# A change to a kernel

A Trainium2 kernel in Tile for eight cores. Each change is traced through the code before it is run; then its result is given, and at the end why.

## The inputs

From the reference program:

~~~python
kernel_name = 'mk_vit_tower_cls_d1_tok_img768_r4_6aee12'
~~~

The reference program's inputs, by name, type and shape, before any split over the cores:

~~~text
x: bfloat16 [64, 3, 224, 224]
cls_tok: bfloat16 [1, 1, 192]
L0_tok_ln1_g: bfloat16 [768]
L0_tok_ln1_b: bfloat16 [768]
L0_tok_W_proj: bfloat16 [768, 192]
L0_tok_b_proj: bfloat16 [192]
L0_tok_ln2_g: bfloat16 [192]
L0_tok_ln2_b: bfloat16 [192]
L0_tok_pos_embedding: bfloat16 [1, 197, 192]
L0_tok_cls_token: bfloat16 [1, 1, 192]
L0_attn_qkv_w: bfloat16 [2304, 192]
L0_attn_proj_w: bfloat16 [192, 768]
L0_attn_proj_b: bfloat16 [192]
L0_attn_tab_kv: bfloat16 [30, 64]
L0_attn_tab_kh: bfloat16 [30, 64]
L0_attn_tab_vv: bfloat16 [30, 64]
L0_attn_tab_vh: bfloat16 [30, 64]
L0_ffn_w_fc_sh: bfloat16 [192, 192]
L0_ffn_w_proj_sh: bfloat16 [192, 192]
L0_ffn_w1: bfloat16 [8, 192, 192]
L0_ffn_w2: bfloat16 [8, 192, 192]
L0_ffn_router_w: bfloat16 [8, 192]
L0_ffn_balance_bias: bfloat16 [8]
~~~

## The kernel

This version passes the check below.

~~~python
import numpy as np
import ml_dtypes
import concourse.bass as bass
import concourse.tile as tile
from concourse import mybir
BF = mybir.dt.bfloat16
FH = mybir.dt.float16
F32 = mybir.dt.float32
I32 = mybir.dt.int32
U32 = mybir.dt.uint32
ALU = mybir.AluOpType
ACT = mybir.ActivationFunctionType
AX = mybir.AxisListType
EPS = 1e-5
NI = 8
N = 198
T = NI * N
D = 192
H = 12
QT = 99
SCALE = 0.125
def input_shard_spec():
    return {"x": (("core_a", "core_b", "hbm"), None, None, None)}
def _consts():
    ident = np.eye(128, dtype=np.float32)
    t = np.arange(N)
    r = t - 1
    oh = np.zeros((29, N), np.float32)
    for a in range(15):
        oh[a] = (r // 14 == a) & (t >= 1)
    for a in range(14):
        oh[15 + a] = (r % 14 == a) & (t >= 1)
    ohv = np.concatenate([oh, np.ones((1, N), np.float32)], 0)
    return ident, oh, ohv.T.copy()
def kernel(tc, ins, outs):
    nc = tc.nc
    out = outs[0]
    bf = ml_dtypes.bfloat16
    ident_np, oh_np, ohv_np = _consts()
    ident_d = nc.inline_tensor(ident_np.astype(bf), name="c_ident")
    oh_d = nc.inline_tensor(np.concatenate([np.tile(oh_np, (1, 24)), np.zeros((35, 24 * N), np.float32)]).astype(bf), name="c_oh")
    zero_d = nc.inline_tensor(np.zeros((35, 9504), bf), name="c_zero")
    ohv_d = nc.inline_tensor(np.ascontiguousarray(np.broadcast_to(
        ohv_np.reshape(2, QT, 1, 30).transpose(1, 0, 2, 3), (QT, 2, H, 30))).reshape(QT, -1).astype(bf), name="c_ohv")
    iota_d = nc.inline_tensor(np.arange(8, dtype=np.float32).reshape(1, 8), name="c_iota")
    A = lambda name: ins[name][:]
    x = ins["x"][:]
    with tc.sbuf_pool(name="persist", bufs=1) as pp, \
            tc.tile_pool(name="dram", bufs=1, space=bass.MemoryType.DRAM) as dp, \
            tc.psum_pool(name="ps", bufs=1) as psp:
        def bank(shape, dt=F32):
            return psp.tile(shape, dt, tag="m", bufs=4, name="m")
        def bank2():
            return psp.tile([128, 2, 512], F32, tag="s", bufs=2, name="s")
        ident = pp.tile([128, 128], BF, name="ident")
        identh = pp.tile([128, 128], FH, name="identh")
        xT = pp.tile([128, 2, T], FH, name="xT")
        bigA = pp.tile([128, 10752], BF, name="bigA")
        bigB = pp.tile([112, 11520], BF, name="bigB")
        bigC = pp.tile([128, 6336], BF, name="bigC")
        OT = bigA[:, 0:6 * T].rearrange("p (t n) -> p t n", t=6)
        OTb = bigC[0:90].rearrange("p (t n) -> p t n", t=4)
        UT = pp.tile([128, 2, 2, 2, 180], BF, name="UT")
        Zt = bigB[0:90].rearrange("p (a g s d) -> p a g s d", a=2, g=2, s=15)
        pT = pp.tile([128, 6, D], BF, name="pT")
        w1s = pp.tile([96, 2, 8 * D], BF, name="w1s")
        wsh = pp.tile([96, 2, 256], BF, name="wsh")
        w2s = pp.tile([128, 12, D], BF, name="w2s")
        w2sh = pp.tile([128, 2, D], BF, name="w2sh")
        rwT = pp.tile([96, 2, 8], BF, name="rwT")
        idc = pp.tile([97, 2, 96], BF, name="idc")
        bb8 = pp.tile([QT, 8], BF, name="bb8")
        iota = pp.tile([QT, 8], F32, name="iota")
        ones = pp.tile([128, 128], BF, name="ones")
        nc.vector.memset(ones[:], 1.0)
        rl_all = pp.tile([QT, 16, 12], F32, name="rl_all")
        epst = pp.tile([128, 1], F32, name="epst")
        nc.vector.memset(epst[:], EPS)
        nc.scalar.preload_act_table_set("natural_log_exp_and_others")
        def rstd(dst, mv):
            np_ = dst.shape[0]
            nc.scalar.activation(dst, mv, ACT.Ln, bias=epst[0:np_])
            nc.scalar.activation(dst, dst, ACT.Exp, scale=-0.5)
        Bd = [dp.tile([15, H, T], BF, name=f"Bd{i}") for i in range(2)]
        Zd = [dp.tile([H, 30, D], BF, name=f"Zd{i}") for i in range(2)]
        h0D = dp.tile([NI, N, D], F32, name="h0D")
        cD = dp.tile([4, 8, 396], BF, name="cD")
        pb_pool = tc.sbuf_pool(name="pb", bufs=1)
        pbp = pb_pool.__enter__()
        wT = pbp.tile([128, 2, 2304], BF, name="wT")
        QQ = pbp.tile([128, 2 * H * 396], BF, name="QQ")
        Qs = [QQ[:, i * H * 396:(i + 1) * H * 396].rearrange("p (h n) -> p h n", h=H) for i in range(2)]
        Ks = [pbp.tile([128, H, 396], BF, name=f"K{i}") for i in range(2)]
        VV = pbp.tile([128, 3 * 2 * H * 94], BF, name="VV")
        Pt = [pbp.tile([128, 2, 396], BF, name=f"P{i}") for i in range(4)]
        Vs = [VV[:, i * 2 * H * 94:(i + 1) * 2 * H * 94].rearrange("p (t h d) -> p t h d", t=2, h=H) for i in range(3)]
        with tc.sbuf_pool(name="pa", bufs=1) as pa:
            img = bigA[0:112].rearrange("p (c f) -> p c f", c=3)
            W = bigC[:, 3456:4608].rearrange("p (a c d) -> p a c d", a=2, c=3)
            g1 = pa.tile([128, 2, 3], BF, name="g1")
            b1 = pa.tile([128, 2, 3], BF, name="b1")
            bp = pa.tile([1, D], BF, name="bp")
            def load_img(c):
                nc.sync.dma_start(out=img[:, c], in_=x[:, c].rearrange("b (h p) w -> b h (p w)", h=14))
            load_img(0)
            nc.scalar.dma_start(out=ident[:], in_=ident_d[:])
            nc.sync.dma_start(out=W, in_=A("L0_tok_W_proj").rearrange("(a f c) d -> f a c d", a=2, c=3))
            nc.scalar.dma_start(out=g1[:], in_=A("L0_tok_ln1_g").rearrange("(a f c) -> f a c", a=2, c=3))
            nc.scalar.dma_start(out=b1[:], in_=A("L0_tok_ln1_b").rearrange("(a f c) -> f a c", a=2, c=3))
            nc.gpsimd.dma_start(out=bp[:], in_=A("L0_tok_b_proj").unsqueeze(0))
            load_img(1)
            load_img(2)
            b2 = pa.tile([112, D], BF, name="b2")
            nc.gpsimd.dma_start(out=b2[:], in_=A("L0_tok_ln2_b").partition_broadcast(112))
            g2 = pa.tile([112, D], BF, name="g2")
            nc.gpsimd.dma_start(out=g2[:], in_=A("L0_tok_ln2_g").partition_broadcast(112))
            pos = A("L0_tok_pos_embedding")
            cls = pa.tile([2, D], BF, name="cls")
            nc.gpsimd.dma_start(out=cls[0:1], in_=A("cls_tok")[0])
            nc.gpsimd.dma_start(out=cls[1:2], in_=A("L0_tok_cls_token")[0])
            cadd = pa.tile([2, D], BF, name="cadd")
            nc.vector.memset(cadd[:], 0.0)
            nc.gpsimd.dma_start(out=cadd[1:2], in_=pos[0, 0:1, :])
            tabs = pa.tile([60, 2, 64], BF, name="tabs")
            tabv = pa.tile([60, 2, 64], BF, name="tabv")
            for dst, kv, kh in ((tabs, "L0_attn_tab_kv", "L0_attn_tab_kh"), (tabv, "L0_attn_tab_vv", "L0_attn_tab_vh")):
                nc.gpsimd.dma_start(out=dst[0:30, 0], in_=A(kv))
                nc.gpsimd.dma_start(out=dst[30:60, 0], in_=A(kh))
            t0 = pa.tile([96, 2, 64], BF, name="t0")
            nc.gpsimd.dma_start(out=t0[:, 0], in_=A("L0_attn_tab_vv")[0].partition_broadcast(96))
            nc.gpsimd.dma_start(out=t0[:, 1], in_=A("L0_attn_tab_vh")[0].partition_broadcast(96))
            pb = pa.tile([96, 2], BF, name="pb")
            nc.gpsimd.dma_start(out=pb[:], in_=A("L0_attn_proj_b").rearrange("(k p) -> p k", p=96))
            rwn = pa.tile([8, D], BF, name="rwn")
            nc.gpsimd.dma_start(out=rwn[:], in_=A("L0_ffn_router_w")[:, :])
            nc.gpsimd.dma_start(out=bb8[:], in_=A("L0_ffn_balance_bias").partition_broadcast(QT))
            nc.gpsimd.dma_start(out=iota[:], in_=iota_d[0].partition_broadcast(QT))
            posb = pa.tile([112, 14, D], BF, name="posb")
            nc.sync.dma_start(
                out=posb[:], in_=pos[0, 1:197, :].rearrange("(h w) d -> h (w d)", h=14).unsqueeze(0).to_broadcast([NI, 14, 14 * D]))
            qkvn = bigC[:, 0:3456].rearrange("p (t c) -> p t c", t=18)
            qv = A("L0_attn_qkv_w").rearrange("(t p) c -> p t c", p=128)
            for q in range(3):
                nc.sync.dma_start(out=qkvn[:, q * 6:q * 6 + 6], in_=qv[:, q * 6:q * 6 + 6])
            pwn = bigC[0:96, 4608:6144].rearrange("p (k e) -> p k e", k=2)
            nc.sync.dma_start(out=pwn, in_=A("L0_attn_proj_w").rearrange("(k p) e -> p k e", p=96))
            ohv = pa.tile([QT, 2, H, 30], BF, name="ohv")
            nc.sync.dma_start(out=ohv[:].rearrange("p t h a -> p (t h a)"), in_=ohv_d[:, :])
            nc.sync.dma_start(out=xT[96:128].bitcast(BF).rearrange("p k n -> p (k n)"), in_=zero_d[0:32, 0:2 * T])
            nc.sync.dma_start(out=wT[96:128].rearrange("p k n -> p (k n)"), in_=zero_d[0:32, 0:4608])
            for i in range(2):
                nc.sync.dma_start(out=Ks[i][64:128].rearrange("p h n -> p (h n)"), in_=oh_d[:, :])
            nc.vector.memset(wsh[:], 0.0)
            nc.vector.memset(w2sh[64:128, 1], 0.0)
            nc.vector.memset(UT[96:128], 0.0)
            for k in range(2):
                nc.sync.dma_start(out=w1s[:, k].rearrange("p (e h) -> p e h", e=8),
                                  in_=A("L0_ffn_w1").rearrange("e (k p) h -> k p e h", p=96)[k])
            nc.sync.dma_start(out=wsh[:, :, 0:D], in_=A("L0_ffn_w_fc_sh").rearrange("(k p) h -> p k h", p=96))
            nc.sync.dma_start(out=w2s[:], in_=A("L0_ffn_w2").rearrange("e h c -> (e h) c").rearrange("(m p) c -> p m c", p=128))
            nc.sync.dma_start(out=w2sh[:, 0], in_=A("L0_ffn_w_proj_sh")[0:128, :])
            nc.sync.dma_start(out=w2sh[0:64, 1], in_=A("L0_ffn_w_proj_sh")[128:192, :])
            jj = [(a, c) for c in range(3) for a in range(2)]
            Wg = pa.tile([128, 6, D], F32, name="Wg")
            Wgb = pa.tile([128, 6, D], FH, name="Wgb")
            Wc = pa.tile([128, 6, D + 1], FH, name="Wc")
            onesh = pa.tile([128, 128], FH, name="onesh")
            nc.vector.tensor_copy(onesh[:], ones[:])
            nc.gpsimd.memset(Wc[:, :, D:D + 1], 1.0)
            imv = img.rearrange("p c (y w q) -> p c w y q", y=16, q=16)
            imr = bigB[:, 0:10752].rearrange("p (w c f) -> p w c f", w=14, c=3)
            nc.vector.tensor_copy(imr[:, :, 0].rearrange("p w (y q) -> p w y q", q=16), imv[:, 0])
            nc.vector.tensor_copy(identh[:], ident[:])
            nc.vector.tensor_copy(imr[:, :, 1].rearrange("p w (y q) -> p w y q", q=16), imv[:, 1])
            nc.vector.tensor_copy(imr[:, :, 2].rearrange("p w (y q) -> p w y q", q=16), imv[:, 2])
            for j, (a, c) in enumerate(jj):
                nc.vector.tensor_scalar(Wg[:, j], W[:, a, c], g1[:, a, c:c + 1], None, ALU.mult)
            nc.scalar.copy(Wgb[:], Wg[:])
            bW = pa.tile([112, D], F32, name="bW")
            def fold():
                ps = bank([128, 512])
                for j in range(6):
                    nc.tensor.matmul(ps[:, 0:D], onesh[:], Wgb[:, j], start=j == 0, stop=j == 5)
                for j, (a, c) in enumerate(jj):
                    nc.tensor.matmul(ps[0:112, D:2 * D], b1[:, a, c:c + 1].to_broadcast([128, 112]), W[:, a, c], start=j == 0, stop=False)
                nc.tensor.matmul(ps[0:112, D:2 * D], ones[0:1, 0:112], bp[:], start=False, stop=True)
                nc.vector.tensor_copy(bW[:], ps[0:112, D:2 * D])
                for j in range(6):
                    nc.vector.scalar_tensor_tensor(Wc[:, j, 0:D], ps[:, 0:D], -1.0 / 768, Wg[:, j], ALU.mult, ALU.add)
            imf = imr.rearrange("p w c f -> p w (c f)")
            st1 = pa.tile([112, 14, 2, 6], F32, name="st1")
            mv1 = pa.tile([112, 14, 2], F32, name="mv1")
            Y = VV[0:112, 0:5376].bitcast(F32).rearrange("p (w d) -> p w d", w=14)
            st2 = pa.tile([112, 14, 6], F32, name="st2")
            mv2 = pa.tile([112, 14, 2], F32, name="mv2")
            st3 = pa.tile([112, 14, 6], F32, name="st3")
            mv3 = pa.tile([112, 14, 2], F32, name="mv3")
            rs1 = pa.tile([112, 14], F32, name="rs1")
            rs2 = pa.tile([112, 14], F32, name="rs2")
            rs3 = pa.tile([112, 14], F32, name="rs3")
            nm = pa.tile([112, 14], F32, name="nm")
            sq = pa.tile([112, 14], F32, name="sq")
            sx = pa.tile([112, 14], F32, name="sx")
            junk = pa.tile([112, 768], BF, name="junk")
            posf = QQ[0:112, 0:5376].bitcast(F32).rearrange("p (w d) -> p w d", w=14)
            xl = QQ[0:112, 5376:8064].bitcast(FH).rearrange("p (w d) -> p w d", w=14)
            nc.gpsimd.tensor_tensor(posf, posb[:], b2[:].unsqueeze(1).to_broadcast([112, 14, D]), ALU.add)
            for i in range(4):
                nc.gpsimd.memset(Pt[i][96:128], 0.0)
            xf_ = xT[:].rearrange("p k (i t) -> p k i t", i=NI)
            xv_ = xT[0:96].rearrange("p k (i t) -> p k i t", i=NI)
            groups = ((0, 4), (4, 8), (8, 12), (12, 14))
            pyvs = {}
            last = {}
            def after(f):
                with tc.issue_after(last["v"].ins), tc.issue_after(last["p"].ins):
                    f()
            def s1(g):
                w0, w1_ = groups[g]
                nw = w1_ - w0
                na = (1, 1, 3, 2)[g]
                py = bank2()
                pyv = pyvs[g] = py[0:112].rearrange("p a (b f) -> p (a b) f", b=2)
                xws = []
                def tr(w):
                    pt = bank([128, 6, 112], BF)
                    for j, (a, c) in enumerate(jj):
                        nc.tensor.transpose(pt[:, j], imr[:, w, c, a * 128:(a + 1) * 128], ident[0:112, 0:112])
                    xw = pa.tile([128, 6, 112], BF, name="xw", bufs=4)
                    nc.scalar.copy(xw[:], pt[:])
                    xws.append(xw)
                def mm(w):
                    for j in range(6):
                        last["p"] = nc.tensor.matmul(pyv[:, w - w0, 0:D + 1], xws[w - w0][:, j], Wc[:, j], start=j == 0, stop=j == 5)
                    if w - w0 >= na:
                        for a in range(2):
                            nc.vector.bn_stats(st1[:, w, a], imf[:, w, a * 384:(a + 1) * 384])
                        nc.vector.bn_aggr(mv1[:, w], st1[:, w].rearrange("p a s -> p (a s)"))
                    else:
                        nc.scalar.activation(junk[:], imf[:, w], ACT.Square, accum_out=sq[:, w:w + 1])
                tr(w0)
                tr(w0 + 1)
                if g == 0:
                    tr(w0 + 2)
                    tr(w0 + 3)
                    fold()
                for w in range(w0, w1_):
                    if g and w + 2 < w1_:
                        tr(w + 2)
                    mm(w)
                wa = slice(w0, w0 + na)
                nc.vector.tensor_scalar(sx[:, wa], pyv[:, 0:na, D], 1.0 / 768, None, ALU.mult)
                nc.vector.tensor_tensor(sx[:, wa], sx[:, wa], sx[:, wa], ALU.mult)
                last["v"] = nc.vector.scalar_tensor_tensor(mv1[:, wa, 1], sq[:, wa], 1.0 / 768, sx[:, wa], ALU.mult, ALU.subtract)
                rstd(rs1[:, w0:w1_], mv1[:, w0:w1_, 1])
            def s2(g):
                w0, w1_ = groups[g]
                ws = slice(w0, w1_)
                for w in range(w0, w1_):
                    nc.vector.scalar_tensor_tensor(Y[:, w], pyvs[g][:, w - w0, 0:D], rs1[:, w:w + 1], bW[:], ALU.mult, ALU.add)
                    nc.vector.bn_stats(st2[:, w], Y[:, w])
                    nc.vector.bn_aggr(mv2[:, w], st2[:, w])
                rstd(rs2[:, ws], mv2[:, ws, 1])
                if g < 2:
                    last["v"] = nc.vector.scalar_tensor_tensor(nm[:, ws], mv2[:, ws, 0], -1.0, rs2[:, ws], ALU.mult, ALU.mult)
                    for w in range(w0, w1_):
                        nc.scalar.activation(Y[:, w], Y[:, w], ACT.Identity, scale=rs2[:, w:w + 1], bias=nm[:, w:w + 1])
                    nc.gpsimd.tensor_tensor(Y[:, ws], Y[:, ws], g2[:].unsqueeze(1).to_broadcast([112, w1_ - w0, D]), ALU.mult)
                    nc.gpsimd.tensor_tensor(Y[:, ws], Y[:, ws], posf[:, ws], ALU.add)
                else:
                    for w in range(w0, w1_):
                        nc.vector.scalar_tensor_tensor(Y[:, w], Y[:, w], mv2[:, w, 0:1], g2[:], ALU.subtract, ALU.mult)
                        last["v"] = nc.vector.scalar_tensor_tensor(Y[:, w], Y[:, w], rs2[:, w:w + 1], posf[:, w], ALU.mult, ALU.add)
            def s3(g):
                w0, w1_ = groups[g]
                nw = w1_ - w0
                ws = slice(w0, w1_)
                for w in range(w0, w1_):
                    nc.vector.bn_stats(st3[:, w], Y[:, w])
                    nc.vector.bn_aggr(mv3[:, w], st3[:, w])
                rstd(rs3[:, ws], mv3[:, ws, 1])
                last["v"] = nc.vector.scalar_tensor_tensor(nm[:, ws], mv3[:, ws, 0], -1.0, rs3[:, ws], ALU.mult, ALU.mult)
                for w in range(w0, w1_):
                    nc.scalar.activation(xl[:, w], Y[:, w], ACT.Identity, scale=rs3[:, w:w + 1], bias=nm[:, w:w + 1])
            def s4(g):
                w0, w1_ = groups[g]
                nw = w1_ - w0
                ws = slice(w0, w1_)
                for k in range(2):
                    pt = bank([128, 4, 112], FH)
                    for w in range(w0, w1_):
                        nc.tensor.transpose(pt[0:96, w - w0], xl[:, w, k * 96:(k + 1) * 96], identh[0:112, 0:112])
                    for b in range(2):
                        o = xv_[:, k, b * 4:b * 4 + 4, 2:198].rearrange("p i (h w) -> p i h w", w=14)[:, :, :, ws]
                        s_ = pt[0:96, 0:nw].rearrange("p w (i h) -> p i h w", i=NI)[:, b * 4:b * 4 + 4]
                        nc.scalar.copy(o, s_)
            def prep_cls():
                cf = pa.tile([2, D], F32, name="cf")
                cb = pa.tile([2, D], FH, name="cb")
                cs = pa.tile([2, 6], F32, name="cs")
                cm = pa.tile([2, 2], F32, name="cm")
                cr = pa.tile([2, 1], F32, name="cr")
                nc.vector.tensor_tensor(cf[:], cls[:], cadd[:], ALU.add)
                nc.sync.dma_start(out=h0D[:, 0:2].rearrange("i t d -> t i d"), in_=cf[:].unsqueeze(1).to_broadcast([2, NI, D]))
                nc.vector.bn_stats(cs[:], cf[:])
                nc.vector.bn_aggr(cm[:], cs[:])
                rstd(cr[:], cm[:, 1:2])
                nc.vector.tensor_scalar(cb[:], cf[:], cm[:, 0:1], cr[:], ALU.subtract, ALU.mult)
                return cb
            def prep_cls2(cb):
                pc = bank([128, 2, 2], FH)
                for k in range(2):
                    nc.tensor.transpose(pc[0:96, k], cb[:, k * 96:(k + 1) * 96], identh[0:2, 0:2])
                for k in range(2):
                    nc.vector.tensor_copy(xv_[:, k, :, 0:2], pc[0:96, k].unsqueeze(1).to_broadcast([96, NI, 2]))
            def prep_w(k, q):
                def f():
                    pt = bank([128, 6, 128], BF)
                    for t in range(6):
                        nc.tensor.transpose(pt[0:96, t], qkvn[:, q * 6 + t, k * 96:(k + 1) * 96], ident[:])
                    (nc.vector.tensor_copy if k else nc.scalar.copy)(wT[0:96, k, q * 768:(q + 1) * 768], pt[0:96].rearrange("p t f -> p (t f)"))
                return f
            tabT = []
            def prep_tab():
                for s, tb in enumerate((tabs, tabv)):
                    nc.vector.tensor_copy(tb[:, 1], tb[:, 0])
                    pt = bank([128, 64], BF)
                    nc.tensor.transpose(pt[:, 0:60], tb[:].rearrange("p a b -> p (a b)"), ident[0:60, 0:60])
                    bd = pa.tile([128, 2, 60], BF, name=f"bd{s}")
                    nc.gpsimd.memset(bd[:], 0.0)
                    tz = pa.tile([128, 2], F32, name=f"tz{s}")
                    nc.vector.tensor_copy(tz[:], pt[:, 0:60].rearrange("p (a r) -> p a r", a=2)[:, :, 0])
                    for hh in range(2):
                        pr = slice(hh * 64, hh * 64 + 64)
                        for a in range(2):
                            nc.vector.tensor_scalar(bd[pr, hh, a * 30:(a + 1) * 30], pt[pr, a * 30:(a + 1) * 30],
                                                    tz[pr, a:a + 1], None, ALU.subtract)
                    tabT.append(bd)
            def prep_u(k, g):
                def f():
                    pu = bank([128, 3, 2, 60])
                    for t in range(3):
                        nc.tensor.matmul(pu[0:96, t].rearrange("p a r -> p (a r)"), qkvn[:, g * 3 + t, k * 96:(k + 1) * 96],
                                         tabT[0][:].rearrange("p a r -> p (a r)"), start=True, stop=True)
                    for a in range(2):
                        (nc.scalar.copy if a else nc.vector.tensor_copy)(
                            UT[0:96, k, a, g].rearrange("p (r h) -> p h r", h=6),
                            pu[0:96].rearrange("p t e r -> p (t e) r")[:, :, a * 30:(a + 1) * 30])
                return f
            def prep_p():
                for t2 in range(2):
                    pt = bank([128, 3, 2, 96], BF)
                    for t in range(3):
                        for k in range(2):
                            nc.tensor.transpose(pt[:, t, k], pwn[:, k, (t2 * 3 + t) * 128:(t2 * 3 + t + 1) * 128], ident[0:96, 0:96])
                    nc.vector.tensor_copy(pT[:, t2 * 3:t2 * 3 + 3], pt[:].rearrange("p t k c -> p t (k c)"))
            zs = pa.tile([120, 6, D], BF, name="zs")
            def prep_z():
                for t2 in range(3):
                    pz = bank([128, 2, D])
                    for e in range(2):
                        nc.tensor.matmul(pz[0:120, e], tabT[1][:].rearrange("p a r -> p (a r)"), pT[:, t2 * 2 + e], start=True, stop=True)
                    (nc.scalar.copy if t2 % 2 else nc.vector.tensor_copy)(zs[:, t2 * 2:t2 * 2 + 2], pz[0:120])
                for hh in range(2):
                    for a in range(2):
                        nc.sync.dma_start(
                            out=Zd[a][:].rearrange("(t e) r c -> r e t c", e=2)[:, hh],
                            in_=zs[hh * 60 + a * 30: hh * 60 + a * 30 + 30])
            def prep_r():
                pr8 = bank([128, 2, 8], BF)
                for k in range(2):
                    nc.tensor.transpose(pr8[0:96, k], rwn[:, k * 96:(k + 1) * 96], ident[0:8, 0:8])
                nc.vector.tensor_copy(rwT[:], pr8[0:96])
            def prep_c():
                ps_ = pa.tile([96, 2, 64], F32, name="ps_")
                for k in range(2):
                    nc.vector.tensor_reduce(ps_[:, k], pwn[:, k].rearrange("p (h d) -> p d h", d=64), axis=AX.X, op=ALU.add)
                tsum = pa.tile([96, 64], F32, name="tsum")
                nc.vector.tensor_tensor(tsum[:], t0[:, 0], t0[:, 1], ALU.add)
                nc.vector.tensor_tensor(ps_[:], ps_[:], tsum[:].unsqueeze(1).to_broadcast([96, 2, 64]), ALU.mult)
                cst = pa.tile([96, 2], F32, name="cst")
                csb = pa.tile([96, 2, 97], BF, name="csb")
                nc.vector.tensor_reduce(cst[:], ps_[:], axis=AX.X, op=ALU.add)
                nc.vector.tensor_tensor(cst[:], cst[:], pb[:], ALU.add)
                nc.vector.tensor_copy(csb[:, :, 0:96], ident[0:96, 0:96].unsqueeze(1).to_broadcast([96, 2, 96]))
                nc.vector.tensor_copy(csb[:, :, 96], cst[:])
                pt = bank([128, 2, 96], BF)
                for k in range(2):
                    nc.tensor.transpose(pt[0:97, k], csb[:, k], ident[0:96, 0:96])
                nc.vector.tensor_copy(idc[:], pt[0:97])
            Bs = pa.tile([90, 2, 2, T], BF, name="Bs")
            nc.gpsimd.memset(Bs[:].rearrange("p a g (i t) -> p (a g) i t", i=NI)[:, :, :, 0:1], 0.0)
            def uw(a, g, k, c0):
                return UT[:, k, a, g, (15 - c0) * 6:(15 - c0) * 6 + (15 - a) * 6]
            def bias(a, g, c0s, ev):
                na = (15 - a) * 6
                bv = Bs[:, a, g].rearrange("p (i t) -> p i t", i=NI)
                pq = bank([128, 4, NI, 14])
                nq = len(c0s)
                for gi, c0 in enumerate(c0s):
                    for k in range(2):
                        if a == 0:
                            rhs = xf_[:, k, :, 1 + c0 * 14:15 + c0 * 14]
                        else:
                            rhs = xf_[:, k, :, 1:197].rearrange("p i (j c) -> p i j c", c=14)[:, :, :, c0]
                        nc.tensor.matmul(pq[0:na, gi], uw(a, g, k, c0), rhs, start=k == 0, stop=k == 1)
                if a == 0:
                    dst = bv[0:na, :, 1 + c0s[0] * 14:1 + c0s[0] * 14 + nq * 14].rearrange("p i (c j) -> p i c j", j=14)
                    src = pq[0:na, 0:nq].rearrange("p c i j -> p i c j")
                else:
                    step = c0s[1] - c0s[0]
                    dst = bv[0:na, :, 1:197].rearrange("p i (j c) -> p i j c", c=14)[:, :, :, c0s[0]:c0s[-1] + 1:step]
                    src = pq[0:na, 0:nq].rearrange("p c i j -> p i j c")
                ev(dst, src)
            def bias_last(a, g):
                na = (15 - a) * 6
                bv = Bs[:, a, g].rearrange("p (i t) -> p i t", i=NI)
                pq = bank([128, NI])
                c0 = 14 if a == 0 else 0
                for k in range(2):
                    nc.tensor.matmul(pq[0:na], uw(a, g, k, c0), xf_[:, k, :, 197], start=k == 0, stop=k == 1)
                nc.vector.tensor_copy(bv[0:na, :, 197], pq[0:na])
                nc.sync.dma_start(out=Bd[a][0:15 - a, g * 6:(g + 1) * 6], in_=Bs[0:na, a, g])
            def bias1(q):
                c0s = ((1, 2, 3, 4), (5, 6, 7, 8), (9, 10, 11, 12), (0, 13))[q]
                for g in range(2):
                    bias(1, g, c0s, (nc.vector.tensor_copy, nc.scalar.copy)[g])
            s1(0)
            s1(1)
            after(prep_tab)
            after(prep_w(0, 0))
            after(prep_w(1, 0))
            s2(0)
            s1(2)
            after(prep_u(0, 0))
            after(prep_u(1, 0))
            s2(1)
            with tc.issue_after(last["v"].ins):
                s3(0)
            with tc.issue_after(last["v"].ins):
                cb = prep_cls()
            after(prep_w(0, 1))
            after(prep_w(1, 1))
            s1(3)
            after(prep_u(0, 1))
            after(prep_u(1, 1))
            s4(0)
            s2(2)
            with tc.issue_after(last["v"].ins):
                s3(1)
            after(prep_w(0, 2))
            after(prep_w(1, 2))
            s2(3)
            s4(1)
            bias1(0)
            s3(2)
            after(prep_p)
            after(lambda: prep_cls2(cb))
            s4(2)
            bias1(1)
            s3(3)
            after(prep_z)
            after(prep_r)
            s4(3)
            nc.sync.dma_start(out=h0D[:, 2:198].rearrange("i (h w) d -> i h (w d)", w=14), in_=Y.rearrange("p w d -> p (w d)"))
            nc.sync.dma_start(out=QQ[93:128], in_=zero_d[:, :])
            nc.sync.dma_start(out=VV[99:128], in_=zero_d[0:29, 0:6768])
            for i in range(3):
                nc.gpsimd.tensor_copy(Vs[i][0:QT, :, :, 64:94], ohv[:])
            for g in range(2):
                for q in range(4):
                    bias(0, g, tuple(range(q * 4, min(q * 4 + 4, 14))), (nc.vector.tensor_copy, nc.scalar.copy)[q % 2])
                bias_last(0, g)
            bias1(2)
            bias1(3)
            bias_last(1, 0)
            bias_last(1, 1)
            after(prep_c)
        pz_pool = tc.sbuf_pool(name="pz", bufs=1, side="right")
        pz = pz_pool.__enter__()
        bT = [pz.tile([97, 2, T], BF, name=f"bT{a}") for a in range(2)]
        cnt = pz.tile([QT, 4], F32, name="cnt")
        cntb = pz.tile([QT, 1], BF, name="cntb")
        good = pz.tile([QT, 2, 192], F32, name="good")
        okf = pz.tile([1, 1], I32, name="okf")
        nc.gpsimd.memset(bT[0][96:97], 1.0)
        for a in range(2):
            nc.gpsimd.memset(bT[a][0:96].rearrange("p k (i t) -> p k i t", i=NI)[:, :, :, 0:1], 0.0)
        def bias_rows(pr):
            cols = slice(pr * 396, (pr + 1) * 396)
            nc.sync.dma_start(out=Qs[pr % 2][64:79], in_=Bd[0][:, :, cols])
            nc.sync.dma_start(out=Qs[pr % 2][79:93], in_=Bd[1][0:14, :, cols])
        def qk(pr, j):
            cols = slice(pr * 396, (pr + 1) * 396)
            m = (j // 2) + 6 * (j % 2)
            pm = bank([128, 512])
            for k in range(2):
                nc.tensor.matmul(pm[:, 0:396], wT[:, k, m * 128:(m + 1) * 128], xT[:, k, cols], start=k == 0, stop=k == 1)
            dst = (Qs if m < 6 else Ks)[pr % 2]
            jh = (m % 6) * 2
            nc.vector.tensor_copy(dst[0:64, jh], pm[0:64, 0:396])
            nc.scalar.copy(dst[0:64, jh + 1], pm[64:128, 0:396])
        def val(im, i):
            kt, vh = divmod(i, 2)
            t0_ = im * N + kt * QT
            pv = bank([128, 6, 64])
            for k in range(2):
                nc.tensor.matmul(pv[0:QT].rearrange("p h d -> p (h d)"), xT[:, k, t0_:t0_ + QT],
                                 wT[:, k, 1536 + vh * 384:1536 + (vh + 1) * 384], start=k == 0, stop=k == 1)
            (nc.vector.tensor_copy if vh else nc.scalar.copy)(Vs[im % 3][0:QT, kt, vh * 6:(vh + 1) * 6, 0:64], pv[0:QT])
        Ps = {}
        Oms = [pbp.tile([QT, 2, 768], BF, name=f"Om{i}") for i in range(2)]
        Obs = [pbp.tile([QT, 2, 2, 30, 6], BF, name=f"Ob{i}") for i in range(2)]
        def scores(n):
            im, hp = divmod(n, 6)
            pr, e = divmod(im, 2)
            Q, K = Qs[pr % 2], Ks[pr % 2]
            S = bank2()
            for s in range(2):
                for kt in range(2):
                    nc.tensor.matmul(S[0:QT, s, kt * N:(kt + 1) * N],
                                     K[:, hp * 2 + s, e * N + kt * QT:e * N + (kt + 1) * QT],
                                     Q[:, hp * 2 + s, e * N:(e + 1) * N], start=True, stop=True)
            P = Ps[n] = Pt[n % 4]
            nc.scalar.activation(P[0:QT], S[0:QT, :, 0:396], ACT.Exp, scale=SCALE)
        def values(n):
            im, hp = divmod(n, 6)
            V, P = Vs[im % 3], Ps[n]
            Om, Ob = Oms[im % 2], Obs[im % 2]
            po = bank([128, 2, 2, 94])
            for qt in range(2):
                for s in range(2):
                    for kt in range(2):
                        nc.tensor.matmul(po[0:QT, qt, s], P[:, s, kt * N + qt * QT:kt * N + (qt + 1) * QT],
                                         V[:, kt, hp * 2 + s, :], start=kt == 0, stop=kt == 1)
            rl = rl_all[:, im * 2:im * 2 + 2, hp * 2:hp * 2 + 2]
            nc.vector.reciprocal(rl, po[0:QT, :, :, 93])
            nc.vector.tensor_tensor(
                Om[:, :, hp * 128:(hp + 1) * 128].rearrange("p q (h d) -> p q h d", d=64), po[0:QT, :, :, 0:64],
                rl.unsqueeze(3).to_broadcast([QT, 2, 2, 64]), ALU.mult)
            g, h6 = divmod(hp * 2, 6)
            nc.vector.tensor_tensor(
                Ob[:, :, g, :, h6:h6 + 2].rearrange("p q a h -> p q h a"), po[0:QT, :, :, 64:94],
                rl.unsqueeze(3).to_broadcast([QT, 2, 2, 30]), ALU.mult)
        def flip(im, qt):
            Om, Ob = Oms[im % 2], Obs[im % 2]
            tok = slice(im * N + qt * QT, im * N + (qt + 1) * QT)
            pt = bank([128, 10, 100], BF)
            for t in range(6):
                nc.tensor.transpose(pt[:, t, 0:QT], Om[:, qt, t * 128:(t + 1) * 128], ident[0:QT, 0:QT])
            for a in range(2):
                for g in range(2):
                    nc.tensor.transpose(pt[0:90, 6 + a * 2 + g, 0:QT],
                                        Ob[:, qt, g, a * 15:a * 15 + 15].rearrange("p a h -> p (a h)"), ident[0:QT, 0:QT])
            (nc.vector.tensor_copy if qt else nc.scalar.copy)(OT[:, :, tok], pt[:, 0:6, 0:QT])
            (nc.scalar.copy if qt else nc.vector.tensor_copy)(OTb[:, :, tok], pt[0:90, 6:10, 0:QT])
        bias_rows(0)
        with tc.manual_schedule(engines={mybir.EngineType.PE}):
            for a in range(2):
                for g in range(2):
                    na = 15 - a
                    zd = Zd[a][:]
                    src = bass.AP(zd.tensor, zd.offset + (g * 6 * 30 + 1 + a) * D, [[D, na], [30 * D, 6], [1, na * D]])
                    zt = nc.sync.dma_start(out=Zt[0:na * 6, a, g, 0:na].rearrange("p s c -> p (s c)"), in_=src)
                    tc.keep_in_program_order(zt)
            for j in range(12):
                qk(0, j)
            for i in range(4):
                val(0, i)
            scores(0)
            for n in range(48):
                im, hp = divmod(n, 6)
                if n % 12 == 0 and n < 36:
                    bias_rows(n // 12 + 1)
                if n < 47:
                    scores(n + 1)
                if n < 36:
                    qk(n // 12 + 1, n % 12)
                if im < 7 and hp < 4:
                    val(im + 1, hp)
                if im and hp in (1, 2):
                    flip(im - 1, hp - 1)
                values(n)
            flip(7, 0)
            flip(7, 1)
        def value_bias():
            for a in range(2):
                na = (15 - a) * 6
                bv = bT[a][0:96].rearrange("p k (i t) -> p k i t", i=NI)
                for mh in range(2):
                    mc = slice(mh * 96, (mh + 1) * 96)
                    def zw(c0, g):
                        return Zt[0:na, a, g, 14 - a - c0, mc]
                    def ot(g):
                        return OTb[0:na, a * 2 + g].rearrange("p (i t) -> p i t", i=NI)
                    for q in range(4):
                        nq = 4 if q < 3 else 2
                        pq = bank([128, 4, NI, 14])
                        for gi in range(nq):
                            c0 = q * 4 + gi
                            for g in range(2):
                                if a == 0:
                                    rhs = ot(g)[:, :, 1 + c0 * 14:15 + c0 * 14]
                                else:
                                    rhs = ot(g)[:, :, 1:197].rearrange("p i (j c) -> p i j c", c=14)[:, :, :, c0]
                                nc.tensor.matmul(pq[0:96, gi], zw(c0, g), rhs, start=g == 0, stop=g == 1)
                        if a == 0:
                            dst = bv[:, mh, :, 1 + q * 56:1 + q * 56 + nq * 14].rearrange("p i (c j) -> p i c j", j=14)
                            src = pq[0:96, 0:nq].rearrange("p c i j -> p i c j")
                        else:
                            dst = bv[:, mh, :, 1:197].rearrange("p i (j c) -> p i j c", c=14)[:, :, :, q * 4:q * 4 + nq]
                            src = pq[0:96, 0:nq].rearrange("p c i j -> p i j c")
                        (nc.vector.tensor_copy if q % 2 else nc.scalar.copy)(dst, src)
                    c0 = 14 if a == 0 else 0
                    pq = bank([128, NI])
                    for g in range(2):
                        nc.tensor.matmul(pq[0:96], zw(c0, g), ot(g)[:, :, 197], start=g == 0, stop=g == 1)
                    nc.vector.tensor_copy(bv[:, mh, :, 197], pq[0:96])
        rlv = rl_all[:].rearrange("p t h -> p (t h)")
        nc.vector.tensor_scalar(good[:, 0], rlv, 1e-30, None, ALU.is_ge)
        nc.vector.scalar_tensor_tensor(good[:, 1], rlv, 1e30, good[:, 0], ALU.is_le, ALU.mult)
        nc.vector.tensor_reduce(cnt[:, 0:1], good[:, 1], axis=AX.X, op=ALU.add)
        nc.vector.tensor_copy(cntb[:], cnt[:, 0:1])
        pk = bank([128, 8])
        nc.tensor.matmul(pk[0:1, 0:1], cntb[:], ones[0:QT, 0:1], start=True, stop=True)
        nc.vector.tensor_copy(okf[:], pk[0:1, 0:1])
        value_bias()
        okv = nc.values_load(okf[0:1, 0:1], min_val=0, max_val=QT * 192)
        with tc.If(okv < QT * 192):
            P2 = pz.tile([QT, 2, 2, N], BF, name="P2")
            mx = pz.tile([QT, 2, 2], F32, name="mx")
            def scores_max(n):
                im, hp = divmod(n, 6)
                pr, e = divmod(im, 2)
                Q, K = Qs[pr % 2], Ks[pr % 2]
                S = bank2()
                for s in range(2):
                    for qt in range(2):
                        nc.tensor.matmul(S[0:QT, s, qt * N:(qt + 1) * N],
                                         Q[:, hp * 2 + s, e * N + qt * QT:e * N + (qt + 1) * QT],
                                         K[:, hp * 2 + s, e * N:(e + 1) * N], start=True, stop=True)
                    nc.vector.tensor_reduce(mx[:, s], S[0:QT, s, 0:2 * N].rearrange("p (q k) -> p q k", q=2), axis=AX.X, op=ALU.max)
                nc.vector.tensor_scalar(mx[:], mx[:], -SCALE, None, ALU.mult)
                P = Ps[n] = Pt[n % 4]
                pt = bank([128, 2, 2, 2, 100], BF)
                for s in range(2):
                    for qt in range(2):
                        nc.scalar.activation(P2[:, s, qt], S[0:QT, s, qt * N:(qt + 1) * N], ACT.Exp,
                                             bias=mx[:, s, qt:qt + 1], scale=SCALE)
                        for kt in range(2):
                            nc.tensor.transpose(pt[0:QT, s, kt, qt, 0:QT], P2[:, s, qt, kt * QT:(kt + 1) * QT], ident[0:QT, 0:QT])
                    nc.vector.tensor_copy(P[0:QT, s].rearrange("p (k q n) -> p k q n", k=2, q=2), pt[0:QT, s, :, :, 0:QT])
            for pr in range(4):
                bias_rows(pr)
                for j in range(12):
                    qk(pr, j)
                for im in (2 * pr, 2 * pr + 1):
                    for i in range(4):
                        val(im, i)
                    for hp in range(6):
                        scores_max(im * 6 + hp)
                        values(im * 6 + hp)
                    flip(im, 0)
                    flip(im, 1)
            value_bias()
        pb_pool.__exit__(None, None, None)
        with tc.sbuf_pool(name="pc", bufs=1) as pc_:
            mine = [pc_.tile([QT, 2, D], BF, name=f"mine{c}") for c in range(8)]
            every = [pc_.tile([QT, 8, 2, D], BF, name=f"every{c}") for c in range(8)]
            h1 = pc_.tile([QT, 16, D], F32, name="h1")
            nc.sync.dma_start(out=h1[:].rearrange("p (i e) d -> p i (e d)", e=2), in_=h0D[:].rearrange("i (p e) d -> p i (e d)", e=2))
            fr = {}
            def proj(ch):
                st = pc_.tile([QT, 4, 6], F32, name="st", bufs=2)
                mv = pc_.tile([QT, 4, 2], F32, name="mv", bufs=2)
                rs = pc_.tile([QT, 4], F32, name="rs", bufs=2)
                nmr = pc_.tile([QT, 4], F32, name="nmr", bufs=2)
                x2 = pc_.tile([QT, 4, D], FH, name="x2", bufs=2)
                for t2 in range(2):
                    po = bank([128, 2, D])
                    b0 = (ch * 2 + t2) * N
                    for e in range(2):
                        gs = slice(b0 + e, b0 + N, 2)
                        for t in range(6):
                            nc.tensor.matmul(po[0:QT, e], OT[:, t, gs], pT[:, t], start=t == 0, stop=False)
                        for a in range(2):
                            for k in range(2):
                                kk = 96 if a else 97
                                nc.tensor.matmul(po[0:QT, e, k * 96:(k + 1) * 96], bT[a][0:kk, k, gs], idc[0:kk, k],
                                                 start=False, stop=a + k == 2)
                    hv = h1[:, ch * 4 + t2 * 2:ch * 4 + t2 * 2 + 2]
                    nc.vector.tensor_tensor(hv, po[0:QT], hv, ALU.add)
                    for e in range(2):
                        tt = t2 * 2 + e
                        nc.vector.bn_stats(st[:, tt], h1[:, ch * 4 + tt])
                        nc.vector.bn_aggr(mv[:, tt], st[:, tt])
                rstd(rs[:], mv[:, :, 1])
                nc.vector.scalar_tensor_tensor(nmr[:], mv[:, :, 0], -1.0, rs[:], ALU.mult, ALU.mult)
                for tt in range(4):
                    nc.scalar.activation(x2[:, tt], h1[:, ch * 4 + tt], ACT.Identity, scale=rs[:, tt:tt + 1], bias=nmr[:, tt:tt + 1])
                fr[ch] = [x2]
            def route(ch):
                x2 = fr[ch][0]
                x2T = pc_.tile([96, 2, 4, QT], FH, name="x2T", bufs=2)
                pt = bank([128, 2, 4, 100], FH)
                for tt in range(4):
                    for k in range(2):
                        nc.tensor.transpose(pt[0:96, k, tt, 0:QT], x2[:, tt, k * 96:(k + 1) * 96], identh[0:QT, 0:QT])
                nc.vector.tensor_copy(x2T[:], pt[0:96, :, :, 0:QT])
                pr_ = bank([128, 4, 8])
                for tt in range(4):
                    for k in range(2):
                        nc.tensor.matmul(pr_[0:QT, tt], x2T[:, k, tt], rwT[:, k], start=k == 0, stop=k == 1)
                sg = pc_.tile([QT, 4, 8], F32, name="sg", bufs=2)
                nc.scalar.activation(sg[:], pr_[0:QT], ACT.Exp, scale=-1.0)
                nc.vector.tensor_scalar(sg[:], sg[:], 1.0, None, ALU.add)
                nc.vector.reciprocal(sg[:], sg[:])
                sb = pc_.tile([QT, 4, 8], F32, name="sb", bufs=2)
                nc.vector.tensor_tensor(sb[:], sg[:], bb8[:].unsqueeze(1).to_broadcast([QT, 4, 8]), ALU.add)
                m8 = pc_.tile([QT, 4, 8], F32, name="m8", bufs=2)
                ix = pc_.tile([QT, 4, 8], U32, name="ix", bufs=2)
                for tt in range(4):
                    nc.vector.max(m8[:, tt], sb[:, tt])
                for tt in range(4):
                    nc.vector.max_index(ix[:, tt], m8[:, tt], sb[:, tt])
                xf = pc_.tile([QT, 4, 2], F32, name="xf", bufs=2)
                nc.vector.tensor_copy(xf[:], ix[:, :, 0:2])
                mk = pc_.tile([QT, 2, 4, 8], F32, name="mk", bufs=2)
                for s in range(2):
                    nc.vector.tensor_tensor(mk[:, s], iota[:].unsqueeze(1).to_broadcast([QT, 4, 8]),
                                            xf[:, :, s].unsqueeze(2).to_broadcast([QT, 4, 8]), ALU.is_equal)
                nc.vector.tensor_tensor(mk[:, 0], mk[:, 0], mk[:, 1], ALU.add)
                nc.vector.tensor_tensor(mk[:, 0], mk[:, 0], sg[:], ALU.mult)
                sm = pc_.tile([QT, 4], F32, name="sm", bufs=2)
                nc.vector.tensor_reduce(sm[:], mk[:, 0], axis=AX.X, op=ALU.add)
                nc.vector.tensor_scalar(sm[:], sm[:], 1e-20, None, ALU.add)
                nc.vector.reciprocal(sm[:], sm[:])
                cw = pc_.tile([QT, 4, 8], BF, name="cw", bufs=2)
                nc.vector.tensor_tensor(cw[:], mk[:, 0], sm[:].unsqueeze(2).to_broadcast([QT, 4, 8]), ALU.mult)
                fr[ch] = [x2T[:].rearrange("p k t n -> p k (t n)"), cw]
            def spread(ch):
                cw = fr[ch][1]
                pt = bank([128, 4, 100], BF)
                for tt in range(4):
                    nc.tensor.transpose(pt[0:8, tt, 0:QT], cw[:, tt], ident[0:QT, 0:QT])
                cT = pc_.tile([8, 4, QT], BF, name="cT", bufs=2)
                nc.vector.tensor_copy(cT[:], pt[0:8, :, 0:QT])
                nc.sync.dma_start(out=cD[ch], in_=cT[:].rearrange("p t n -> p (t n)"))
                cbc = pc_.tile([128, 4, 3, 396], BF, name="cbc", bufs=2)
                cv = cD[ch].rearrange("(m e) n -> e m n", e=2)
                nc.sync.dma_start(out=cbc[:, :, 0], in_=cv[0].partition_broadcast(128))
                nc.sync.dma_start(out=cbc[0:64, :, 1], in_=cv[0].partition_broadcast(64))
                nc.sync.dma_start(out=cbc[64:128, :, 1], in_=cv[1].partition_broadcast(64))
                nc.sync.dma_start(out=cbc[:, :, 2], in_=cv[1].partition_broadcast(128))
                fr[ch][1] = cbc[:].rearrange("p m r n -> p (m r) n")
            def fc1(ch, hs, mp):
                x2v = fr[ch][0]
                pf = bank2()
                for s in range(2):
                    m = mp * 2 + s
                    for k in range(2):
                        lw = w1s[:, k, m * 128:(m + 1) * 128] if m < 12 else wsh[:, k, (m - 12) * 128:(m - 11) * 128]
                        nc.tensor.matmul(pf[:, s, 0:396], lw, x2v[:, k], start=k == 0, stop=k == 1)
                hr = pc_.tile([128, 2, 396], BF, name="hr", bufs=3)
                nc.scalar.activation(hr[:], pf[:, :, 0:396], ACT.Relu)
                hv = hs[:, mp * 2:mp * 2 + 2]
                if mp in (6, 1, 4):
                    nc.scalar.activation(hv, hr[:], ACT.Square)
                else:
                    nc.vector.tensor_tensor(hv, hr[:], hr[:], ALU.mult)
            def gate(ch, hs, mp):
                hv = hs[:, mp * 2:mp * 2 + 2]
                (nc.gpsimd if mp in (0, 2) else nc.vector).tensor_tensor(hv, hv, fr[ch][1][:, mp * 2:mp * 2 + 2], ALU.mult)
            def fc2(ch, hs):
                for t2 in range(2):
                    po = bank([128, 2, D])
                    for e in range(2):
                        tt = t2 * 2 + e
                        ts_ = slice(tt * QT, (tt + 1) * QT)
                        for m_, m in enumerate((12, 13) + tuple(range(12))):
                            rw = w2s[:, m] if m < 12 else w2sh[:, m - 12]
                            nc.tensor.matmul(po[0:QT, e], hs[:, m, ts_], rw, start=m_ == 0, stop=m_ == 13)
                    im = ch * 2 + t2
                    nc.vector.tensor_tensor(mine[im][:], po[0:QT], h1[:, im * 2:im * 2 + 2], ALU.add)
            ov = out[:, :, :].rearrange("(r i) (p e) d -> i p r (e d)", r=8, e=2)
            with tc.collective(replica_groups=[list(range(8))], shared_outs=[e[:] for e in every], sems=8) as cc:
                def send(im):
                    cc.remote_dma_broadcast_einops(every[im][:], mine[im][:], remote_sem=cc.sems[im], repeat="R p t d -> S p R t d")
                def store(im):
                    cc.wait_inc(cc.sems[im], 16, acquire=[every[im][:]])
                    nc.sync.dma_start(out=ov[im], in_=every[im][:].rearrange("p r t d -> p r (t d)"))
                with tc.manual_schedule(engines={mybir.EngineType.PE, mybir.EngineType.SP}):
                    proj(0)
                    proj(1)
                    route(0)
                    for ch in range(4):
                        hs = pc_.tile([128, 14, 396], BF, name="hs", bufs=1)
                        for i, mp in enumerate((6, 0, 1, 2, 3, 4, 5)):
                            fc1(ch, hs, mp)
                            if i == 2 and ch == 0:
                                spread(0)
                            if i == 3 and ch < 3:
                                route(ch + 1)
                        for mp in range(6):
                            gate(ch, hs, mp)
                        if ch < 2:
                            proj(ch + 2)
                        if ch < 3:
                            spread(ch + 1)
                        fc2(ch, hs)
                        send(ch * 2)
                        send(ch * 2 + 1)
                        if ch == 2:
                            for im in range(4):
                                store(im)
                    for im in range(4, 8):
                        store(im)
        pz_pool.__exit__(None, None, None)
~~~

## The check

Each version is built for the chip and then run in the instruction-level simulator with its race detector on. The run must end, and the outputs must be finite and agree with the reference within bounds. A version can fail by a data race, a semaphore race, a deadlock, NaN or inf, wrong values, a read of memory that it has not written, or a refusal by the build. The simulator fills memory that was never written with NaN and refuses most reads of bytes that still belong to an earlier tile. Tile gives a tile its slot at its first write; tiles of one tag take their slots in the order in which the code first writes them, while other ready work may be reordered; a deadlock over slots is found when the kernel is built.

## Change 1, to the kernel above

~~~diff
--- before.py
+++ after.py
@@ -479,6 +479,9 @@
         pz_pool = tc.sbuf_pool(name="pz", bufs=1, side="right")
         pz = pz_pool.__enter__()
         bT = [pz.tile([97, 2, T], BF, name=f"bT{a}") for a in range(2)]
+        h1 = pz.tile([QT, 16, D], F32, name="h1")
+        h1_load = nc.sync.dma_start(out=h1[:].rearrange("p (i e) d -> p i (e d)", e=2), in_=h0D[:].rearrange("i (p e) d -> p i (e d)", e=2))
+        tc.keep_in_program_order(h1_load)
         cnt = pz.tile([QT, 4], F32, name="cnt")
         cntb = pz.tile([QT, 1], BF, name="cntb")
         good = pz.tile([QT, 2, 192], F32, name="good")
@@ -667,15 +670,13 @@
         with tc.sbuf_pool(name="pc", bufs=1) as pc_:
             mine = [pc_.tile([QT, 2, D], BF, name=f"mine{c}") for c in range(8)]
             every = [pc_.tile([QT, 8, 2, D], BF, name=f"every{c}") for c in range(8)]
-            h1 = pc_.tile([QT, 16, D], F32, name="h1")
-            nc.sync.dma_start(out=h1[:].rearrange("p (i e) d -> p i (e d)", e=2), in_=h0D[:].rearrange("i (p e) d -> p i (e d)", e=2))
             fr = {}
             def proj(ch):
                 st = pc_.tile([QT, 4, 6], F32, name="st", bufs=2)
                 mv = pc_.tile([QT, 4, 2], F32, name="mv", bufs=2)
                 rs = pc_.tile([QT, 4], F32, name="rs", bufs=2)
                 nmr = pc_.tile([QT, 4], F32, name="nmr", bufs=2)
-                x2 = pc_.tile([QT, 4, D], FH, name="x2", bufs=2)
+                x2 = pc_.tile([QT, 4, D], FH, name="x2", bufs=4)
                 for t2 in range(2):
                     po = bank([128, 2, D])
                     b0 = (ch * 2 + t2) * N
@@ -770,9 +771,9 @@
                     nc.vector.tensor_tensor(hv, hr[:], hr[:], ALU.mult)
             def gate(ch, hs, mp):
                 hv = hs[:, mp * 2:mp * 2 + 2]
-                (nc.gpsimd if mp in (0, 2) else nc.vector).tensor_tensor(hv, hv, fr[ch][1][:, mp * 2:mp * 2 + 2], ALU.mult)
-            def fc2(ch, hs):
-                for t2 in range(2):
+                (nc.gpsimd if mp in (0, 1, 2) else nc.vector).tensor_tensor(hv, hv, fr[ch][1][:, mp * 2:mp * 2 + 2], ALU.mult)
+            def fc2(ch, hs, t2):
+                if True:
                     po = bank([128, 2, D])
                     for e in range(2):
                         tt = t2 * 2 + e
@@ -793,26 +794,26 @@
                     proj(0)
                     proj(1)
                     route(0)
+                    proj(2)
+                    spread(0)
+                    proj(3)
                     for ch in range(4):
                         hs = pc_.tile([128, 14, 396], BF, name="hs", bufs=1)
                         for i, mp in enumerate((6, 0, 1, 2, 3, 4, 5)):
                             fc1(ch, hs, mp)
-                            if i == 2 and ch == 0:
-                                spread(0)
                             if i == 3 and ch < 3:
                                 route(ch + 1)
                         for mp in range(6):
                             gate(ch, hs, mp)
-                        if ch < 2:
-                            proj(ch + 2)
+                        fc2(ch, hs, 0)
                         if ch < 3:
                             spread(ch + 1)
-                        fc2(ch, hs)
+                        if ch:
+                            store(ch * 2 - 2)
+                            store(ch * 2 - 1)
+                        fc2(ch, hs, 1)
                         send(ch * 2)
                         send(ch * 2 + 1)
-                        if ch == 2:
-                            for im in range(4):
-                                store(im)
-                    for im in range(4, 8):
-                        store(im)
+                    store(6)
+                    store(7)
         pz_pool.__exit__(None, None, None)
~~~

### Trace

1. Hunks in order.
   - `h1` ([99,16,192] F32) moves from pool `pc` to `pz`. Its load from `h0D` is issued before attention, with `tc.keep_in_program_order(h1_load)`.
   - The old `h1` tile and load are removed, and tag `x2` goes from 2 to 4 slots.
   - `gate` sends mp 1 to GpSimd as well.
   - `fc2` takes `t2` and does one half per call.
   - `proj(2)`, `spread(0)` and `proj(3)` come before the chunk loop, and `spread(ch+1)` sits between the two `fc2` halves.
   - Stores move to one chunk behind the sends; `store(6)` and `store(7)` come last.

2. Who writes `h0D` before the early load? `prep_cls` writes `h0D[:, 0:2]`, and the DMA from `Y` writes `h0D[:, 2:198]`. Both are traced before `pz` opens, and together they cover tokens 0..197. The load covers all 8 images with p 0..98 and e 0..1, which is 198 tokens. Tile tracks this DRAM tile's writes, so the read waits for both completions.

3. Can the early load block the sync queue for ever? It waits for the two `h0D` writes and for all users of `pa`, since `pz` takes some of the bytes of that closed pool. Those depend on the patch, bias and `prep_c` work traced earlier. None of it needs `bias_rows(0)` or the `Zt` loads that follow. No cycle appears. How `keep_in_program_order` acts outside a `manual_schedule` block is not printed.

4. Slots of `x2`: `proj(0)`, `proj(1)`, `proj(2)` and `proj(3)` write four tiles before `route(1)` reads the second. With `bufs=4` each has its own slot, and `fr[1]` to `fr[3]` still hold live tiles. Each route replaces only its own entry. For `spread(0)`, `fr[0]` is `[x2T, cw]` after `route(0)`, and `proj(2)` writes only `fr[2]`.

5. Tags with two slots: `st`, `mv`, `rs` and `nmr` of `proj(2)` reuse those of `proj(0)`, whose readers are inside `proj(0)`. `cw` of chunk 2 is written in `route(2)` during chunk 1; `cw` of chunk 0 was last read by `spread(0)`. `cbc` of chunk 2 is written by `spread(2)` after chunk 1's gates and reuses chunk 0's slot, last read by chunk 0's gates. `cbc` of chunk 3 likewise reuses chunk 1's. `x2T` of chunk 2 reuses chunk 0's, whose `fc1` readers have been issued. Every release is upstream.

6. `hs` has one slot. Chunk 1's first `fc1` needs both chunk 0 `fc2` halves, and both precede it on PE. PSUM tag `m` has 4 slots. `spread(ch+1)` takes one between the halves, and its DVE copy frees it without needing later PE work.

7. Is the extra GpSimd gate legal? `hv` and `fr[ch][1][:, 2:4]` are both SBUF BF tiles, shape [128,2,396], and no PSUM operand appears. For mp 1 the preceding writer is the ScalarE Square, a dependency Tile orders. Both gate inputs start at partition 0.

8. Stores: at ch 1, `store(0)` and `store(1)` wait on `cc.sems[0]` and `cc.sems[1]`; every core issued sends 0 and 1 at the end of chunk 0. At ch 3, stores 4 and 5 follow sends 4 and 5 from chunk 2. The last two follow sends 6 and 7. Each image has its own semaphore and one wait, so all eight are stored once. Do the waits stall work needed by their own senders? For their data, sends `ch*2-2` and `ch*2-1` need only the previous chunk's `mine`. The `spread` DMAs of ch+1 are ahead of the stores on SP. No loop closes across cores.

9. Space while `pb` is live. `persist` with 32-byte rounding: 256+256+6336+21504+23040+12672+2880+2304+6144+1024+4608+768+32+384+32+32+256+768+32 = 83328. `pb`: 9216+19008+19008+13536+4×1600 (Pt padded from 1584)+6144+2880 = 76192. `pz`: bT 12672, h1 12288, cnt, cntb and okf 96, good 1536, P2 1600, mx 32 = 28224. The total is 187744, which fits.

10. Space while `pc` is live. `pz` closes only after `pc`, so `persist`, `pz` and `pc` coexist, P2 and mx included. `pc` after the change:
    - mine 6144, every 49152: 55296.
    - st 192, mv 64, rs 64, nmr 64: 55680.
    - x2 4×1536 = 6144: 61824.
    - x2T 2×1600: 65024. sg, sb, m8 and ix 1024: 66048.
    - xf 64, mk 512, sm 64, cw 128: 66816.
    - cT 1600: 68416. cbc 2×9504: 87424.
    - hr 3×1600: 92224. hs 11104: 103328.

    The sum is 83328+28224+103328 = 214880 bytes.

11. The Trainium skill's SBUF page gives 224 KiB active less 16 KiB of descriptor scratch, about 208 KiB, or 212992 bytes. The new sum is 1888 above that. Does rounding decide it? Without padding, the savings are: epst 28, bb8 16, P2 16, mx 16, cnt 16, cntb 30, okf 28, rs and nmr 64, x2T 32, sm 32, cT 16, hr 48, hs 16. That is 358 in all, leaving 214522, still 1530 over.

12. Does the old layout agree with this limit? `h1` was 12288 in either pool, so its move changes nothing here. The old `x2` used 3072 bytes less: 214880 − 3072 = 211808, or 1184 under. The passing code fits, and the two extra `x2` slots exceed the remaining room.

13. The data flow, slot order and semaphores all trace clean. The one finding is the space total in the tail phase, where long-lived `pz` (P2 and mx still included) meets `pc` with its two extra `x2` slots. It would be met at build, before any simulation. Left uncertain is the exact usable limit, which the page gives as approximate. The forecast is a refusal for lack of SBUF space.

Verdict before the run: the build refuses it (chance of passing: 27 in 100).

### Result

The version was refused by the build.

~~~text
ValueError: Not enough space for pool "pc" with 100.90625 kb per partition, max_allocated=0 in MemoryType.SB. There was 98.90625 kb per partition left
Pool allocated at kernel.py:746
~~~

## Trying a fix

Steps 10 to 12 found it. Their 103328 bytes for `pc` are the message's 100.90625 kb; 98.90625 kb is 101280, so 2048 bytes must go. Three `x2` slots return 1536, which is too little; one `cT` slot returns 800 more.

~~~diff
--- before.py
+++ after.py
@@ -677,5 +677,5 @@
                 rs = pc_.tile([QT, 4], F32, name="rs", bufs=2)
                 nmr = pc_.tile([QT, 4], F32, name="nmr", bufs=2)
-                x2 = pc_.tile([QT, 4, D], FH, name="x2", bufs=4)
+                x2 = pc_.tile([QT, 4, D], FH, name="x2", bufs=3)
                 for t2 in range(2):
                     po = bank([128, 2, D])
@@ -745,5 +745,5 @@
                 for tt in range(4):
                     nc.tensor.transpose(pt[0:8, tt, 0:QT], cw[:, tt], ident[0:QT, 0:QT])
-                cT = pc_.tile([8, 4, QT], BF, name="cT", bufs=2)
+                cT = pc_.tile([8, 4, QT], BF, name="cT", bufs=1)
                 nc.vector.tensor_copy(cT[:], pt[0:8, :, 0:QT])
                 nc.sync.dma_start(out=cD[ch], in_=cT[:].rearrange("p t n -> p (t n)"))
~~~

The pool falls to 100992 bytes, 288 below the room named. `proj(3)` can take the `x2` slot of `proj(0)`, since `route(0)` reads it earlier on PE. Each `cT` is read only by its own `cD` store, issued before the next `spread`, so one slot closes no cycle. What remains is a fault hidden behind the refusal, in the early `h1` load or the moved stores; both trace clean. Chance of passing: 87 in 100.

The patched version passed the check.

The run confirms that `pc` now fits and that the early `h1` load and moved stores pass; neither edit was tested alone, and the patched version was not run on a chip. The patch cures the fault. It gives up a fourth `x2` slot, so `proj(3)` waits for `route(0)`, and the second `cT` slot, so a `spread` copy waits for the preceding `cD` store. Dropping one `hr` slot instead of the `cT` slot would also fit by arithmetic.

## Why change 1 failed

The rule comes from the message: a pool must fit in what the still-open pools leave on each partition. `pz` closes only after `pc`, so moving `h1` took 12288 bytes off both the demand and the room. Before the change `pc` needed 112544 bytes against 113568. Those 1024 free bytes protected these lines; two more `x2` slots take 3072.

On a chip. The build refuses this version, so no program exists and nothing reaches a chip.

The trace in hindsight. The forecast was right. Steps 10 to 12 decided it, and the recounts of `persist` (83328) and `pz` (28224) hold.

Two margins are off by 160 bytes. Step 11 says "1888 above that"; the overrun is 2048. Step 12 says "1184 under"; the room left before the change was 1024. Both, and the unpadded "still 1530 over" of step 11, rest on a limit of 212992, which the skill page gives only as approximate. With the trace's pool sums, the message implies 212832; the lines that take the other bytes are not printed.

The refusal settles the doubt in step 13 about the usable limit. It did not test the ordering and semaphore steps. The patched version keeps the early load, the moved stores and the split `fc2`, and passed. The slot reasoning of step 4 was tested there only with three `x2` slots. The trace named no second fault, and the run of the patched version showed none.

To carry over. When a change adds slots or tiles to a pool in a nearly full SBUF, add up in bytes every pool still open beside it, including small tiles from an earlier phase that sit in a pool closing later. A tile moved between two pools that are open together frees nothing in that phase.
